# A change to a kernel

A Trainium2 kernel in Tile. Each change is traced through the code before it is run; then its result is given, and at the end why.

## The inputs

From the reference program:

~~~python
kernel_name = 'mk_gnn_resnorm_d1_gnn_r8_7450f4'
_drawn_inputs = setup_inputs
def setup_inputs(seed: int=0):
    np.random.seed(seed)
    _w = jnp.asarray
    def _rec_inputs():
        import jax
        import jax.numpy as jnp
        _gk = jax.random.key(seed)
        x = -0.0002117 + 1 * jax.random.normal(jax.random.fold_in(_gk, 1), (12500, 256), jnp.float32)
        src = jax.random.randint(jax.random.fold_in(_gk, 2), (200000,), 0, 12500, jnp.int32)
        dst = jnp.minimum((12500 * jax.random.uniform(jax.random.fold_in(_gk, 3), (200000,)) ** 2.0).astype(jnp.int32), 99999)
        _o = jnp.argsort(dst, stable=True)
        src = src[_o]
        dst = dst[_o]
        return (x, src, dst)
    x, src, dst = _rec_inputs()
    def _L0_gnn_setup():
        import jax, jax.numpy as jnp
        import numpy as np
        N_NODES = 12500
        N_EDGES = 200000
        D_FEAT = 256
        HIDDEN = 256
        OUT = 256
        def _glorot(key, shape):
            fan_in, fan_out = shape
            lim = np.sqrt(6.0 / (fan_in + fan_out))
            return jax.random.uniform(key, shape, jnp.float32, -lim, lim)
        def _sage_conv(x, src, dst, W_l, b_l, W_r):
            msgs = x[src]
            agg = jax.ops.segment_sum(msgs, dst, num_segments=N_NODES)
            deg = jax.ops.segment_sum(jnp.ones((src.shape[0],), x.dtype), dst, num_segments=N_NODES)
            mean = agg / jnp.maximum(deg, 1.0)[:, None]
            return mean @ W_l + b_l + x @ W_r
        key = jax.random.key(seed)
        ks = jax.random.split(key, 8)
        x = jax.random.normal(ks[0], (N_NODES, D_FEAT), jnp.float32)
        edge_index = jax.random.randint(ks[1], (2, N_EDGES), 0, N_NODES, jnp.int64)
        return {'x': x, 'edge_index': edge_index, 'W1_l': _glorot(ks[2], (D_FEAT, HIDDEN)), 'b1': jnp.zeros((HIDDEN,), jnp.float32), 'W1_r': _glorot(ks[3], (D_FEAT, HIDDEN)), 'W2_l': _glorot(ks[4], (HIDDEN, HIDDEN)), 'b2': jnp.zeros((HIDDEN,), jnp.float32), 'W2_r': _glorot(ks[5], (HIDDEN, HIDDEN)), 'W3': _glorot(ks[6], (HIDDEN, OUT)), 'b3': jnp.zeros((OUT,), jnp.float32)}
    _L0_gnn_all = _L0_gnn_setup()
    _L0_gnn_in = {k: v for k, v in _L0_gnn_all.items() if k in ('W1_l', 'b1', 'W1_r', 'W2_l', 'b2', 'W2_r', 'W3', 'b3')}
    del _L0_gnn_all
    return {'x': x, 'src': src, 'dst': dst, 'L0_gnn_W1_l': _L0_gnn_in['W1_l'], 'L0_gnn_b1': _L0_gnn_in['b1'], 'L0_gnn_W1_r': _L0_gnn_in['W1_r'], 'L0_gnn_W2_l': _L0_gnn_in['W2_l'], 'L0_gnn_b2': _L0_gnn_in['b2'], 'L0_gnn_W2_r': _L0_gnn_in['W2_r'], 'L0_gnn_W3': _L0_gnn_in['W3'], 'L0_gnn_b3': _L0_gnn_in['b3']}
def setup_inputs(seed=0):
    import zlib
    import numpy as np
    out = dict(_drawn_inputs(seed))
    spreads = {'L0_gnn_b1': (0.0, 0.1), 'L0_gnn_b2': (0.0, 0.1), 'L0_gnn_b3': (0.0, 0.1)}
    factors = {}
    for name, (base, spread) in spreads.items():
        noise = np.random.default_rng([zlib.crc32(name.encode()), seed]).standard_normal(out[name].shape)
        drawn = base * np.exp(spread * noise) if base else spread * noise
        out[name] = jnp.asarray(drawn.astype(out[name].dtype))
    for name, factor in factors.items():
        out[name] = (out[name] * factor).astype(out[name].dtype)
    return out
~~~

## The kernel

This version passes the check below. Parts that the changes do not touch are left out, as marked.

~~~python
from contextlib import ExitStack
import concourse.bass as bass
import concourse.tile as tile
from concourse import mybir
from concourse._compat import with_exitstack
F32 = mybir.dt.float32
BF16 = mybir.dt.bfloat16
I32 = mybir.dt.int32
U16 = mybir.dt.uint16
AF = mybir.ActivationFunctionType
OP = mybir.AluOpType
PSUM = bass.MemoryType.PSUM
DRAM = bass.MemoryType.DRAM
DVE = mybir.EngineType.DVE
P = 128
LN_EPS = 1e-5
def kernel_body(tc, x, src, dst, w1l, b1, w1r, w2l, b2, w2r, w3, b3, out):
    args = (x, src, dst, w1l, b1, w1r, w2l, b2, w2r, w3, b3, out)
    flag = tc.nc.dram_tensor("unfit_d", (1, 1), I32).ap()
    by_runs(tc, *args, flag)
    with tc.tile_pool(name="flag", bufs=1) as pool:
        unfit_i = pool.tile([1, 1], I32, name="unfit_i")
        tc.nc.sync.dma_start(unfit_i, flag)
        unfit = tc.nc.values_load(
            unfit_i[0:1, 0:1], min_val=0, max_val=1,
            skip_runtime_bounds_check_because="it is clamped to 0..1 where it is made")
    with tc.If(unfit > 0):
        by_sorting(tc, *args)
@with_exitstack
def by_runs(
    ctx: ExitStack,
    tc: tile.TileContext,
    x: bass.AP,
    src: bass.AP,
    dst: bass.AP,
    w1l: bass.AP,
    b1: bass.AP,
    w1r: bass.AP,
    w2l: bass.AP,
    b2: bass.AP,
    w2r: bass.AP,
    w3: bass.AP,
    b3: bass.AP,
    out: bass.AP,
    flag: bass.AP,
):
    nc = tc.nc
    N, D = x.shape
    E = src.shape[0]
    NB = -(-N // P)
    NC = D // P
    G, W = 4, 32
    NT = -(-E // P)
# ... lines 54 to 59 stand in the diff
    h_d = dram.tile([NB * P, D], F32, name="h_d")
    src_t = consts.tile([P, CH * P], I32, name="src_t")
    lo_t = consts.tile([P, CH * P], BF16, name="lo_t")
    lo2 = consts.tile([P, NG], F32, name="lo2")
    base = consts.tile([1, NG], I32, name="base")
    ident = consts.tile([P, P], F32, name="ident")
    lane = consts.tile([P, P], F32, name="lane")
    ones = consts.tile([P, P], F32, name="ones")
    with tc.tile_pool(name="setup", bufs=1) as su, \
            tc.tile_pool(name="setup_ps", bufs=2, space=PSUM) as su_ps:
        def edges(a, first, name, fill):
            t = su.tile([P, CH, P], I32, name=name)
            nc.vector.memset(t[:, CH - 1], fill)
            n = E - first
            whole = (CH - 1) * P * P
            nc.sync.dma_start(t[:, :CH - 1], a[first:first + whole].rearrange(
                "(c p l) -> p c l", p=P, l=P))
            rows = (n - whole) // P
            if rows:
                nc.sync.dma_start(t[:rows, CH - 1], a[first + whole:first + whole + rows * P].rearrange(
                    "(p l) -> p l", l=P))
            rest = n - whole - rows * P
            if rest:
                nc.sync.dma_start(t[rows:rows + 1, CH - 1, :rest], a[None, E - rest:E])
            return t
        src_i = edges(src, 0, "src_i", 0)
        dst_i = edges(dst, 0, "dst_i", FAR)
        nxt_i = edges(dst, 1, "nxt_i", FAR)
        f4_i = su.tile([G, NG], I32, name="f4_i")
        nc.vector.memset(f4_i, 0)
        whole = (NT // G) * G
        with nc.allow_non_contiguous_dma(reason="one edge of each tile"):
            nc.scalar.dma_start(f4_i[:, :NT // G], dst[0:whole * P].rearrange(
                "(g j l) -> j g l", j=G, l=P)[:, :, 0])
            if NT > whole:
                left = NT - whole
                nc.scalar.dma_start(
                    f4_i[0:left, NT // G:NG],
                    dst[whole * P:whole * P + (left - 1) * P + 1:P][:, None])
        diff = su.tile([P, P], I32, name="diff")
# ... lines 100 to 105 stand in the diff
        nc.vector.memset(ones, 1.0)
        def columns(t, to, name):
            for c0 in range(0, CH, 4):
                n = min(4, CH - c0)
                ps = su_ps.tile([P, 4, P], F32, name=name + "_ps", tag="col")
                for c in range(n):
                    nc.tensor.transpose(ps[:, c], t[:, c0 + c], ident)
                nc.vector.tensor_copy(to[:, c0 * P:(c0 + n) * P],
                                      ps[:, :n].rearrange("p c l -> p (c l)"))
        src_f = su.tile([P, CH, P], F32, name="src_f")
        nc.vector.tensor_copy(src_f, src_i)
        columns(src_f, src_t, "src")
        dst_f = su.tile([P, CH, P], F32, name="dst_f")
        nc.vector.tensor_copy(dst_f, dst_i)
        first = su.tile([P, CH], F32, name="first")
        nc.vector.tensor_copy(first, dst_i[:, :, 0])
        rel = su.tile([P, CH, P], F32, name="rel")
        nc.vector.tensor_tensor(rel, dst_f, first.unsqueeze(2).to_broadcast([P, CH, P]),
                                op=OP.subtract)
        columns(rel, lo_t, "lo")
        f4 = su.tile([G, NG], F32, name="f4")
        nc.vector.tensor_copy(f4, f4_i)
        nc.vector.tensor_scalar(base, f4_i[0:1], float(N - 1), None, op0=OP.min)
        sel = su.tile([G, P], F32, name="sel")
        quarter = su.tile([G, P], I32, name="quarter")
        nc.gpsimd.iota(quarter, pattern=[[1, P]], base=0, channel_multiplier=-W)
        q_f = su.tile([G, P], F32, name="q_f")
        nc.vector.tensor_copy(q_f, quarter)
        q_ge = su.tile([G, P], F32, name="q_ge")
        nc.vector.tensor_scalar(q_ge, q_f, 0.0, None, op0=OP.is_ge)
        nc.vector.scalar_tensor_tensor(sel, q_f, float(W), q_ge, op0=OP.is_lt, op1=OP.mult)
        sel0 = su.tile([1, P], F32, name="sel0")
        nc.vector.memset(sel0, -1.0)
        place = su_ps.tile([P, NG], F32, name="place", bufs=1)
        nc.tensor.matmul(place, lhsT=sel, rhs=f4, start=True, stop=False)
        nc.tensor.matmul(place, lhsT=sel0, rhs=f4[0:1], start=False, stop=True)
        within = su.tile([P, 1], I32, name="within")
        nc.vector.tensor_scalar(within, part, W - 1, None, op0=OP.bitwise_and)
# ... lines 144 to 151 stand in the diff
        nc.vector.scalar_tensor_tensor(scr, dst_f, 0.0, nxt_f, op0=OP.add, op1=OP.is_gt,
                                       accum_out=bad[:, 0:1])
        known = su.tile([P, CH, P], F32, name="known")
        nc.vector.tensor_scalar(known, dst_f, float(N), None, op0=OP.is_lt)
        nc.vector.scalar_tensor_tensor(scr, rel, float(W), known, op0=OP.is_ge, op1=OP.mult,
                                       accum_out=bad[:, 1:2])
        scr2 = su.tile([P, NG], F32, name="scr2")
        nc.vector.tensor_scalar(scr2, lo2, float(P), 0.0, op0=OP.is_ge, op1=OP.add,
                                accum_out=bad[:, 2:3])
        few = (1 << 16) // (P * G) - 2
        if NG > few:
# ... lines 163 to 169 stand in the diff
        unfit = su.tile([1, 1], I32, name="unfit")
        nc.vector.tensor_scalar(unfit, n_bad, 1.0, None, op0=OP.min)
        nc.sync.dma_start(flag, unfit)
    def weight(w, name):
        t = consts.tile([P, NC, w.shape[1]], F32, name=name)
        nc.scalar.dma_start(t, w.rearrange("(c p) f -> p c f", p=P))
# ... lines 176 to 186 stand in the diff
    NP = NB * P + P
    sums = keep.tile([P, NC, NP], F32, name="sums")
    nc.vector.memset(sums, 0.0)
    degs = keep.tile([1, NP], U16, name="degs")
    nc.vector.memset(degs, 0.0)
    rdeg = keep.tile([P, NB], F32, name="rdeg")
    NGOT = 4
    DW = D + 8
    got = []
    for i in range(NGOT):
        g = keep.tile([P, G, DW], F32, name=f"got{i}")
        nc.vector.memset(g[:, :, D:D + 1], 1.0)
        got.append(g)
    work = ctx.enter_context(tc.tile_pool(name="work", bufs=2))
    agg_ps = ctx.enter_context(tc.tile_pool(name="agg_ps", bufs=2, space=PSUM))
# ... lines 202 to 209 stand in the diff
                _, at = nc.values_load_multi_w_load_instructions(
                    base[0:1, t:t + n], engines=[DVE], min_val=0, max_val=N - 1,
                    skip_runtime_bounds_check_because="destinations are nodes, and clamped")
            g = got[t % NGOT]
            for j in range(G):
# ... lines 215 to 232 stand in the diff
                                 start=True, stop=True)
            own = sums[:, :, bass.ds(at[t % REGS], P)]
            if width > D:
                nc.tensor.matmul(sum_ps[0:1, NC], lhsT=some[:, D:D + 1], rhs=two,
                                 start=True, stop=True)
# ... lines 238 to 332 stand in the diff
    tc: tile.TileContext,
    x: bass.AP,
    src: bass.AP,
    dst: bass.AP,
    w1l: bass.AP,
    b1: bass.AP,
    w1r: bass.AP,
    w2l: bass.AP,
    b2: bass.AP,
    w2r: bass.AP,
    w3: bass.AP,
    b3: bass.AP,
    out: bass.AP,
):
    nc = tc.nc
    N, D = x.shape
    E = src.shape[0]
    NB = -(-N // P)
    NC = D // P
    EP = max(p for p in range(1, P + 1) if E % p == 0)
    EC = E // EP
    NT = (E + NB * (P - 1)) // P
    NCHUNK = next(c for c in (4, 2, 1) if EC % c == 0)
    CW = EC // NCHUNK
    NONE = 128
    FAR = float((1 << 23) + P - 1)
    assert D % P == 0 and D + 1 <= 512 and NB <= P and P * NT < (1 << 23)
    consts = ctx.enter_context(tc.tile_pool(name="consts", bufs=1))
    dram = ctx.enter_context(tc.tile_pool(name="dram", bufs=1, space=DRAM))
    edges_d = dram.tile([P * NT, 1], I32, name="edges_d")
    h_d = dram.tile([NB * P, D], F32, name="h_d")
    edges_sb = consts.tile([P, NT], I32, name="edges_sb")
    rows = consts.tile([P, NT], I32, name="rows")
    lo_f = consts.tile([P, NT], F32, name="lo_f")
    block = consts.tile([1, NT], I32, name="block")
    diff = consts.tile([P, P], I32, name="diff")
    nc.gpsimd.iota(diff, pattern=[[1, P]], base=0, channel_multiplier=-1)
    lane = consts.tile([P, P], F32, name="lane")
    nc.gpsimd.iota(lane, pattern=[[1, P]], base=0, channel_multiplier=0,
                   allow_small_or_imprecise_dtypes=True)
    ident = consts.tile([P, P], F32, name="ident")
    nc.vector.tensor_scalar(ident, diff, 0.0, None, op0=OP.is_equal)
    ones = consts.tile([P, P], F32, name="ones")
    nc.vector.memset(ones, 1.0)
    def weight(w, name):
        t = consts.tile([P, NC, w.shape[1]], F32, name=name)
        nc.scalar.dma_start(t, w.rearrange("(c p) f -> p c f", p=P))
        return t
    w1l_sb, w1r_sb = weight(w1l, "w1l_sb"), weight(w1r, "w1r_sb")
    w2l_sb, w2r_sb, w3_sb = weight(w2l, "w2l_sb"), weight(w2r, "w2r_sb"), weight(w3, "w3_sb")
    b1_sb = consts.tile([1, D], F32, name="b1_sb")
    nc.scalar.dma_start(b1_sb, b1[None, :])
    b3_sb = consts.tile([1, D], F32, name="b3_sb")
    nc.scalar.dma_start(b3_sb, b3[None, :])
    b2_sb = consts.tile([P, NC], F32, name="b2_sb")
    with nc.allow_non_contiguous_dma(reason="a bias, one element per partition"):
        nc.scalar.dma_start(b2_sb, b2.rearrange("(c p) -> p c", p=P))
    eps = consts.tile([P, 1], F32, name="eps")
    nc.vector.memset(eps, LN_EPS)
    def after(later, earlier, reason):
        tc.add_manual_dep(later.ins, earlier.ins.name, mybir.DependencyInfo(
            mybir.DependencyClass.Sync, mybir.DependencyReason.DATA), reason=reason)
    with tc.tile_pool(name="sort", bufs=1) as sort, \
            tc.tile_pool(name="scan", bufs=3) as scan, \
            tc.tile_pool(name="sort_ps", bufs=1, space=PSUM) as sort_ps:
        dst_i = sort.tile([EP, EC], I32, name="dst_i")
        nc.sync.dma_start(dst_i, dst.rearrange("(p c) -> p c", p=EP))
        src_i = sort.tile([EP, EC], I32, name="src_i")
        nc.sync.dma_start(src_i, src.rearrange("(p c) -> p c", p=EP))
        nc.vector.memset(edges_sb, NONE)
        fill = nc.sync.dma_start(edges_d.rearrange("(p t) one -> p (t one)", p=P), edges_sb)
        hi_i = sort.tile([EP, EC], I32, name="hi_i")
        nc.vector.tensor_scalar(hi_i, dst_i, 7, None, op0=OP.logical_shift_right)
        hi = sort.tile([EP, EC], BF16, name="hi")
        nc.vector.tensor_copy(hi, hi_i)
        lo_i = sort.tile([EP, EC], I32, name="lo_i")
        nc.vector.tensor_scalar(lo_i, dst_i, P - 1, None, op0=OP.bitwise_and)
        packed = sort.tile([EP, EC], I32, name="packed")
        nc.vector.scalar_tensor_tensor(packed, src_i, 256.0, lo_i, op0=OP.mult, op1=OP.add)
        hist = sort.tile([EP, NB], F32, name="hist")
        for k in range(NB):
            eq = scan.tile([EP, EC], BF16, name="eq_all")
            nc.vector.tensor_scalar(eq, hi, float(k), 0.0, op0=OP.is_equal, op1=OP.add,
                                    accum_out=hist[:, k:k + 1])
        before = sort.tile([P, P], F32, name="before")
        nc.vector.tensor_scalar(before, diff, 0.0, None, op0=OP.is_gt)
        upto = sort.tile([P, P], F32, name="upto")
        nc.vector.tensor_scalar(upto, diff, 0.0, None, op0=OP.is_ge)
        def n_tiles(counts_ps, shape, name):
            f = sort.tile(shape, F32, name=name + "_f")
            nc.vector.tensor_scalar(f, counts_ps, float(P - 1), None, op0=OP.add)
# ... lines 424 to 431 left out
        nc.tensor.matmul(counts, lhsT=ones[:EP, :EP], rhs=hist, start=True, stop=True)
        earlier = sort_ps.tile([EP, NB], F32, name="earlier")
        nc.tensor.matmul(earlier, lhsT=before[:EP, :EP], rhs=hist, start=True, stop=True)
        tiles = n_tiles(counts, [EP, NB], "tiles")
        ends = sort.tile([EP, NB], F32, name="ends")
        nc.vector.tensor_tensor_scan(ends, ones[:EP, :NB], tiles, 0.0, op0=OP.mult, op1=OP.add)
        starts = sort.tile([EP, NB], F32, name="starts")
        nc.vector.tensor_sub(starts, ends, tiles)
        slots = sort.tile([EP, NB], F32, name="slots")
        nc.vector.tensor_scalar(slots, starts, float(P), -1.0, op0=OP.mult, op1=OP.add)
# ... lines 442 to 444 left out
        nc.tensor.matmul(counts_t, lhsT=hist, rhs=ones[:EP, :1], start=True, stop=True)
# ... lines 446 to 450 left out
        tile_no = sort.tile([NB, NT], F32, name="tile_no")
        nc.gpsimd.iota(tile_no, pattern=[[1, NT]], base=0, channel_multiplier=0,
                       allow_small_or_imprecise_dtypes=True)
        past = sort.tile([NB, NT], F32, name="past")
        nc.vector.tensor_scalar(past, tile_no, ends_t, None, op0=OP.is_ge)
        for t0 in range(0, NT, 512):
            n = min(512, NT - t0)
            block_ps = sort_ps.tile([1, 512], F32, name="block_ps")
            nc.tensor.matmul(block_ps[:, :n], lhsT=ones[:NB, :1], rhs=past[:, t0:t0 + n],
                             start=True, stop=True)
            nc.vector.tensor_scalar(block[:, t0:t0 + n], block_ps[:, :n], float(NB - 1), None,
# ... lines 462 to 465 left out
        for c in range(NCHUNK):
            c0 = c * CW
            slot = scan.tile([EP, CW], F32, name="slot", bufs=2)
            nc.vector.memset(slot, FAR)
            for k in range(NB):
                eq = scan.tile([EP, CW], BF16, name="eq")
                nc.vector.tensor_scalar(eq, hi[:, c0:c0 + CW], float(k), None, op0=OP.is_equal)
                run = scan.tile([EP, CW], F32, name="run")
                nc.vector.tensor_tensor_scan(run, ones_b, eq, last[:, k:k + 1], op0=OP.mult,
                                             op1=OP.add)
                nc.vector.copy_predicated(slot, eq.bitcast(U16), run)
                if c + 1 < NCHUNK:
                    nc.scalar.copy(last[:, k:k + 1], run[:, CW - 1:CW])
            slot_i = scan.tile([EP, CW], I32, name="slot_i", bufs=2)
            nc.vector.tensor_copy(slot_i, slot)
            slot_t = scan.tile([EP, CW], I32, name="slot_t", bufs=2)
            nc.vector.tensor_scalar(slot_t, slot_i, 7, None, op0=OP.logical_shift_right)
            slot_l = scan.tile([EP, CW], I32, name="slot_l", bufs=2)
            nc.vector.tensor_scalar(slot_l, slot_i, P - 1, None, op0=OP.bitwise_and)
            place = scan.tile([EP, CW], I32, name="place", bufs=2)
            nc.vector.scalar_tensor_tensor(place, slot_l, float(NT), slot_t, op0=OP.mult,
                                           op1=OP.add)
            for j in range(CW):
                s = nc.gpsimd.indirect_dma_start(
# ... lines 490 to 492 left out
                    bounds_check=P * NT - 1, oob_is_err=False)
# ... lines 494 to 496 left out
                scatters.append(s)
        sorted_in = nc.sync.dma_start(edges_sb, edges_d.rearrange("(p t) one -> p (t one)", p=P))
# ... lines 499 to 501 left out
        lo_all = sort.tile([P, NT], I32, name="lo_all")
        nc.vector.tensor_scalar(lo_all, edges_sb, 255, None, op0=OP.bitwise_and)
        nc.vector.tensor_copy(lo_f, lo_all)
    keep = ctx.enter_context(tc.tile_pool(name="keep", bufs=1))
    sums = keep.tile([P, NB, D + 1], F32, name="sums")
    nc.vector.memset(sums, 0.0)
    rdeg = keep.tile([P, NB], F32, name="rdeg")
    NG = 12
    got = []
    for i in range(NG):
        g = keep.tile([P, D + 1], F32, name=f"got{i}")
        nc.vector.memset(g[:, D:D + 1], 1.0)
        got.append(g)
    work = ctx.enter_context(tc.tile_pool(name="work", bufs=2))
    hot = ctx.enter_context(tc.tile_pool(name="hot", bufs=4))
    agg_ps = ctx.enter_context(tc.tile_pool(name="agg_ps", bufs=3, space=PSUM))
    tr_ps = ctx.enter_context(tc.tile_pool(name="tr_ps", bufs=2, space=PSUM))
    mm_ps = ctx.enter_context(tc.tile_pool(name="mm_ps", bufs=1, space=PSUM))
    REGS = 8
    def aggregate(table, width):
        at = []
        for t in range(NT):
            if t % REGS == 0:
                n = min(REGS, NT - t)
                _, at = nc.values_load_multi_w_load_instructions(
                    block[0:1, t:t + n], engines=[DVE], min_val=0, max_val=NB - 1,
                    skip_runtime_bounds_check_because="block is clamped to 0..NB-1 where it is made")
            g = got[t % NG]
            nc.gpsimd.indirect_dma_start(
                out=g[:, :D], out_offset=None, in_=table,
                in_offset=bass.IndirectOffsetOnAxis(ap=rows[:, t:t + 1], axis=0))
            one = hot.tile([P, P], F32, name="one")
            nc.vector.tensor_scalar(one, lane, lo_f[:, t:t + 1], None, op0=OP.is_equal)
            ps = agg_ps.tile([P, D + 1], F32, name="ps")
            nc.tensor.matmul(ps[:, :width], lhsT=one, rhs=g[:, :width], start=True, stop=True)
            own = sums[:, bass.ds(at[t % REGS], 1), :width].rearrange("p b f -> p (b f)")
            nc.vector.tensor_add(own, own, ps[:, :width])
    def load_rows(table, n_rows, b0, nb, name):
        t = work.tile([P, 2, D], F32, name=name)
        full = min(nb, (n_rows - b0 * P) // P)
        if full:
            nc.sync.dma_start(t[:, :full], table[b0 * P:(b0 + full) * P, :].rearrange(
                "(b p) f -> p b f", p=P))
        if full < nb:
            left = n_rows - (b0 + full) * P
            nc.vector.memset(t[:, full], 0.0)
            nc.sync.dma_start(t[:left, full], table[(b0 + full) * P:n_rows, :])
        return t
    def transposed(t, nb, name):
        ps = tr_ps.tile([P, NC, 2, P], F32, name=name + "_ps", tag="tr")
        for c in range(NC):
            for b in range(nb):
                nc.tensor.transpose(ps[:, c, b], t[:, b, c * P:(c + 1) * P], ident)
        s = work.tile([P, NC, 2, P], F32, name=name, tag=name if name == "h2_t" else "own_t")
        nc.any.tensor_copy(s[:, :, :nb], ps[:, :, :nb])
        return s
    def means(b0, nb):
        m = work.tile([P, 2, D], F32, name="mean")
        for b in range(nb):
            nc.scalar.activation(m[:, b], sums[:, b0 + b, :D], AF.Copy,
                                 scale=rdeg[:, b0 + b:b0 + b + 1])
        return transposed(m, nb, "mean_t")
    pairs = [(b0, min(2, NB - b0)) for b0 in range(0, NB, 2)]
    aggregate(x, D + 1)
    deg = work.tile([P, NB], F32, name="deg", bufs=1)
    nc.vector.tensor_scalar(deg, sums[:, :, D], 1.0, None, op0=OP.max)
    nc.vector.reciprocal(rdeg, deg)
    for b0, nb in pairs:
        x_t = transposed(load_rows(x, N, b0, nb, "x_sb"), nb, "x_t")
        mean_t = means(b0, nb)
        nc.gpsimd.memset(sums[:, b0:b0 + nb, :D], 0.0)
        h = work.tile([P, 2, D], F32, name="h")
        for b in range(nb):
            ps = mm_ps.tile([P, D], F32, name="h_ps", bufs=2)
            nc.tensor.matmul(ps, lhsT=ones[:1, :], rhs=b1_sb, start=True, stop=False)
            for c in range(NC):
                nc.tensor.matmul(ps, lhsT=x_t[:, c, b], rhs=w1r_sb[:, c], start=False, stop=False)
            for c in range(NC):
                nc.tensor.matmul(ps, lhsT=mean_t[:, c, b], rhs=w1l_sb[:, c], start=False,
                                 stop=c == NC - 1)
            nc.scalar.activation(h[:, b], ps, AF.Relu)
        nc.sync.dma_start(h_d[b0 * P:(b0 + nb) * P, :].rearrange("(b p) f -> p b f", p=P), h[:, :nb])
    aggregate(h_d, D)
    for b0, nb in pairs:
        h_t = transposed(load_rows(h_d, NB * P, b0, nb, "h"), nb, "h_t")
        x_sb = load_rows(x, N, b0, nb, "x_sb")
        mean_t = means(b0, nb)
        n = nb * P
        flat = [t.rearrange("p c b n -> p c (b n)") for t in (mean_t, h_t)]
        ps = mm_ps.tile([P, NC, 2 * P], F32, name="h2_ps")
        h2_t = work.tile([P, NC, 2 * P], F32, name="h2_t")
        for o in range(NC):
            for i, (t, w) in enumerate(zip(flat[::-1], (w2r_sb, w2l_sb))):
                for c in range(NC):
                    nc.tensor.matmul(ps[:, o, :n], lhsT=w[:, c, o * P:(o + 1) * P], rhs=t[:, c, :n],
                                     start=i == 0 and c == 0, stop=i == 1 and c == NC - 1)
            nc.scalar.activation(h2_t[:, o, :n], ps[:, o, :n], AF.Relu, bias=b2_sb[:, o:o + 1])
        z = work.tile([P, 2, D], F32, name="z")
        mv = work.tile([P, 2, 2], F32, name="mv")
        for b in range(nb):
            y = mm_ps.tile([P, D], F32, name="h_ps", bufs=2)
            nc.tensor.matmul(y, lhsT=ones[:1, :], rhs=b3_sb, start=True, stop=False)
            for c in range(NC):
                nc.tensor.matmul(y, lhsT=h2_t[:, c, b * P:(b + 1) * P], rhs=w3_sb[:, c],
                                 start=False, stop=c == NC - 1)
            nc.vector.tensor_add(z[:, b], y, x_sb[:, b])
            stats = work.tile([P, 6], F32, name="stats")
            nc.vector.bn_stats(stats, z[:, b])
            nc.vector.bn_aggr(mv[:, b], stats)
        std = work.tile([P, 2], F32, name="std")
        nc.scalar.activation(std[:, :nb], mv[:, :nb, 1], AF.Sqrt, bias=eps)
        rstd = work.tile([P, 2], F32, name="rstd")
        nc.vector.reciprocal(rstd[:, :nb], std[:, :nb])
        o = z
        for b in range(nb):
            nc.vector.tensor_scalar(o[:, b], z[:, b], mv[:, b, 0:1], rstd[:, b:b + 1],
                                    op0=OP.subtract, op1=OP.mult)
        full = min(nb, (N - b0 * P) // P)
        if full:
            nc.sync.dma_start(out[b0 * P:(b0 + full) * P, :].rearrange("(b p) f -> p b f", p=P),
                              o[:, :full])
        if full < nb:
            left = N - (b0 + full) * P
            nc.sync.dma_start(out[(b0 + full) * P:N, :], o[:left, full])
_INS = ["x", "src", "dst", "L0_gnn_W1_l", "L0_gnn_b1", "L0_gnn_W1_r", "L0_gnn_W2_l", "L0_gnn_b2",
        "L0_gnn_W2_r", "L0_gnn_W3", "L0_gnn_b3"]
def kernel(**inputs):
# ... lines 629 to 635 left out
    for name in _INS:
        a = _np.ascontiguousarray(inputs[name])
        arrays[f"in_{name}_dram"] = a
        args.append(nc.dram_tensor(f"in_{name}_dram", a.shape, _mybir.dt.from_np(a.dtype), kind="ExternalInput").ap())
    shape = inputs["x"].shape
    args.append(nc.dram_tensor("out_0_dram", shape, _mybir.dt.float32, kind="ExternalOutput").ap())
# ... lines 642 to 645 left out
~~~

## The check

Each version is built for the chip and then run in the instruction-level simulator with its race detector on. The run must end, and the outputs must be finite and agree with the reference within bounds. A version can fail by a data race, a semaphore race, a deadlock, NaN or inf, wrong values, a read of memory that it has not written, or a refusal by the build. The simulator fills memory that was never written with NaN and refuses most reads of bytes that still belong to an earlier tile. Tile gives a tile its slot at its first write; tiles of one tag take their slots in the order in which the code first writes them, while other ready work may be reordered; a deadlock over slots is found when the kernel is built.

## Change 1, to the kernel above

~~~diff
--- before.py
+++ after.py
@@ -54,6 +54,7 @@
     NG = -(-NT // G)
     CH = -(-NT // P)
     FAR = 1 << 20
+    SLACK = 8
     assert D % P == 0 and E % 2 == 0 and G * W == P
     consts = ctx.enter_context(tc.tile_pool(name="consts", bufs=1))
     dram = ctx.enter_context(tc.tile_pool(name="dram", bufs=1, space=DRAM))
@@ -100,6 +101,9 @@
         nc.gpsimd.iota(diff, pattern=[[1, P]], base=0, channel_multiplier=-1)
         nc.gpsimd.iota(lane, pattern=[[1, P]], base=0, channel_multiplier=0,
                        allow_small_or_imprecise_dtypes=True)
+        fours = su.tile([1, NG], F32, name="fours")
+        nc.gpsimd.iota(fours, pattern=[[1, NG]], base=0, channel_multiplier=0,
+                       allow_small_or_imprecise_dtypes=True)
         part = su.tile([P, 1], I32, name="part")
         nc.gpsimd.iota(part, pattern=[[1, 1]], base=0, channel_multiplier=1)
         nc.vector.tensor_scalar(ident, diff, 0.0, None, op0=OP.is_equal)
@@ -144,8 +148,8 @@
         within_f = su.tile([P, 1], F32, name="within_f")
         nc.vector.tensor_copy(within_f, within)
         nc.vector.tensor_scalar(lo2, place, within_f, None, op0=OP.add)
-        bad = su.tile([P, 4], F32, name="bad")
-        nc.vector.memset(bad[:, 3:4], 0.0)
+        bad = su.tile([P, 5], F32, name="bad")
+        nc.vector.memset(bad[:, 3:5], 0.0)
         scr = su.tile([P, CH, P], F32, name="scr")
         nxt_f = su.tile([P, CH, P], F32, name="nxt_f")
         nc.vector.tensor_copy(nxt_f, nxt_i)
@@ -163,7 +167,14 @@
             scr3 = su.tile([1, NG], F32, name="scr3")
             nc.vector.scalar_tensor_tensor(scr3[:, :NG - few], f4[0:1, :NG - few], 0.0, f4[0:1, few:],
                                            op0=OP.add, op1=OP.is_equal, accum_out=bad[0:1, 3:4])
-        bad_ps = su_ps.tile([1, 4], F32, name="bad_ps", bufs=1)
+        gone = su.tile([1, NG], F32, name="gone")
+        nc.vector.tensor_scalar(gone, fours, float(G) / NT, -float(SLACK) / NT, op0=OP.mult, op1=OP.add)
+        nc.vector.tensor_scalar(gone, gone, 0.0, None, op0=OP.max)
+        nc.vector.tensor_tensor(gone, gone, gone, op=OP.mult)
+        scr4 = su.tile([1, NG], F32, name="scr4")
+        nc.vector.scalar_tensor_tensor(scr4, gone, float(N), f4[0:1], op0=OP.mult, op1=OP.is_gt,
+                                       accum_out=bad[0:1, 4:5])
+        bad_ps = su_ps.tile([1, 5], F32, name="bad_ps", bufs=1)
         nc.tensor.matmul(bad_ps, lhsT=ones[:, :1], rhs=bad, start=True, stop=True)
         n_bad = su.tile([1, 1], F32, name="n_bad")
         nc.vector.tensor_reduce(n_bad, bad_ps, axis=mybir.AxisListType.X, op=OP.add)
@@ -176,11 +187,11 @@
         return t
     w1l_sb, w1r_sb = weight(w1l, "w1l_sb"), weight(w1r, "w1r_sb")
     w2l_sb, w2r_sb, w3_sb = weight(w2l, "w2l_sb"), weight(w2r, "w2r_sb"), weight(w3, "w3_sb")
-    def bias(b, name):
-        t = consts.tile([1, D], F32, name=name)
-        nc.scalar.dma_start(t, b[None, :])
-        return t
-    b1_sb, b2_sb, b3_sb = bias(b1, "b1_sb"), bias(b2, "b2_sb"), bias(b3, "b3_sb")
+    biases = consts.tile([P, 3, D], F32, name="biases")
+    for i, b in enumerate((b1, b2, b3)):
+        nc.scalar.dma_start(biases[:, i], b[None, :].to_broadcast([P, D]))
+    zeros = consts.tile([P, NC, P], F32, name="zeros")
+    nc.vector.memset(zeros, 0.0)
     eps = consts.tile([P, 1], F32, name="eps")
     nc.vector.memset(eps, LN_EPS)
     keep = ctx.enter_context(tc.tile_pool(name="keep", bufs=1))
@@ -202,8 +213,37 @@
     tr_ps = ctx.enter_context(tc.tile_pool(name="tr_ps", bufs=2, space=PSUM))
     mm_ps = ctx.enter_context(tc.tile_pool(name="mm_ps", bufs=2, space=PSUM))
     REGS = 8
-    def aggregate(table, width):
+    def select(t):
+        one = work.tile([P, G, W], F32, name="one", bufs=4)
+        nc.vector.tensor_tensor(
+            one, lo_t[:, t * G:(t + 1) * G].unsqueeze(2).to_broadcast([P, G, W]),
+            lane[:, :W].unsqueeze(1).to_broadcast([P, G, W]), op=OP.is_equal)
+        two = work.tile([P, P], F32, name="two", bufs=4)
+        nc.vector.tensor_scalar(two, lane, lo2[:, t:t + 1], None, op0=OP.is_equal)
+        return one, two
+    def left_after(t):
+        if t == NG - 1:
+            return NB
+        gone = N * (max(G * (t + 1) - SLACK, 0) / NT) ** 2 - 1
+        return min(max(int(gone // P), 0), NB)
+    AHEAD = 2
+    def layer(table, width, block, n_pieces):
+        queue = []
+        def advance(i):
+            p, left = queue[i]
+            next(p)
+            queue[i] = p, left - 1
+            if left == 1:
+                del queue[i]
+        def begin(n):
+            nonlocal begun
+            while begun < n:
+                queue.append((block(begun), n_pieces))
+                advance(len(queue) - 1)
+                begun += 1
         at = []
+        chosen = [select(t) for t in range(min(AHEAD, NG))]
+        begun = 0
         for t in range(NG):
             if t % REGS == 0:
                 n = min(REGS, NG - t)
@@ -215,18 +255,19 @@
                 nc.gpsimd.indirect_dma_start(
                     out=g[:, j, :D], out_offset=None, in_=table,
                     in_offset=bass.IndirectOffsetOnAxis(ap=src_t[:, t * G + j:t * G + j + 1], axis=0))
-            one = work.tile([P, G, W], F32, name="one", bufs=4)
-            nc.vector.tensor_tensor(
-                one, lo_t[:, t * G:(t + 1) * G].unsqueeze(2).to_broadcast([P, G, W]),
-                lane[:, :W].unsqueeze(1).to_broadcast([P, G, W]), op=OP.is_equal)
-            two = work.tile([P, P], F32, name="two", bufs=4)
-            nc.vector.tensor_scalar(two, lane, lo2[:, t:t + 1], None, op0=OP.is_equal)
+            if t + AHEAD < NG:
+                chosen.append(select(t + AHEAD))
+            one, two = chosen[t]
             part_ps = agg_ps.tile([P, D + 1], F32, name="part_ps")
             for j in range(G):
                 nc.tensor.matmul(part_ps[j * W:(j + 1) * W, :width], lhsT=one[:, j],
                                  rhs=g[:, j, :width], start=True, stop=True)
             some = work.tile([P, D + 1], F32, name="some", bufs=3)
             nc.scalar.copy(some[:, :width], part_ps[:, :width])
+            if t:
+                begin(left_after(t - 1))
+            for _ in range(-(-sum(left for _, left in queue) // 3)):
+                advance(0)
             sum_ps = agg_ps.tile([P, NC + 1, P], F32, name="sum_ps")
             for c in range(NC):
                 nc.tensor.matmul(sum_ps[:, c], lhsT=some[:, c * P:(c + 1) * P], rhs=two,
@@ -238,95 +279,91 @@
                 deg = degs[:, bass.ds(at[t % REGS], P)]
                 nc.vector.tensor_add(deg, deg, sum_ps[0:1, NC])
             nc.vector.tensor_add(own, own, sum_ps[:, :NC])
-    def load_rows(table, n_rows, b0, nb, name):
-        t = work.tile([P, 2, D], F32, name=name)
-        full = min(nb, (n_rows - b0 * P) // P)
-        if full:
-            nc.sync.dma_start(t[:, :full], table[b0 * P:(b0 + full) * P, :].rearrange(
-                "(b p) f -> p b f", p=P))
-        if full < nb:
-            left = n_rows - (b0 + full) * P
-            nc.vector.memset(t[:, full], 0.0)
-            nc.sync.dma_start(t[:left, full], table[(b0 + full) * P:n_rows, :])
+        begin(NB)
+        while queue:
+            for i in reversed(range(len(queue))):
+                advance(i)
+    def load_rows(table, n_rows, b, name):
+        t = work.tile([P, D], F32, name=name, bufs=3)
+        n = min(P, n_rows - b * P)
+        if n < P:
+            nc.vector.memset(t, 0.0)
+        nc.sync.dma_start(t[:n], table[b * P:b * P + n, :])
         return t
-    def transposed(t, nb, name):
-        ps = tr_ps.tile([P, NC, 2, P], F32, name=name + "_ps", tag="tr")
+    def transposed(t, ps, name):
         for c in range(NC):
-            for b in range(nb):
-                nc.tensor.transpose(ps[:, c, b], t[:, b, c * P:(c + 1) * P], ident)
-        s = work.tile([P, NC, 2, P], F32, name=name, tag=name if name == "h2_t" else "own_t")
-        nc.any.tensor_copy(s[:, :, :nb], ps[:, :, :nb])
+            nc.tensor.transpose(ps[:, c], t[:, c * P:(c + 1) * P], ident)
+        s = work.tile([P, NC, P], F32, name=name)
+        nc.scalar.copy(s, ps[:, :NC])
         return s
-    def sage(own_t, b0, nb, wl, wr, b_sb, name):
-        h = work.tile([P, 2, D], F32, name=name, tag="h")
-        for b in range(nb):
-            n0 = (b0 + b) * P
-            ps = mm_ps.tile([P, 2, D], F32, name="sage_ps")
-            for c in range(NC):
-                nc.tensor.matmul(ps[:, 0], lhsT=sums[:, c, n0:n0 + P], rhs=wl[:, c],
-                                 start=c == 0, stop=c == NC - 1)
-            nc.tensor.matmul(ps[:, 1], lhsT=ones[:1, :], rhs=b_sb, start=True, stop=False)
-            for c in range(NC):
-                nc.tensor.matmul(ps[:, 1], lhsT=own_t[:, c, b], rhs=wr[:, c], start=False,
-                                 stop=c == NC - 1)
-            one = work.tile([P, D], F32, name="own_part")
-            nc.scalar.copy(one, ps[:, 1])
-            pre = work.tile([P, D], F32, name="pre")
-            nc.vector.scalar_tensor_tensor(pre, ps[:, 0], rdeg[:, b0 + b:b0 + b + 1], one,
-                                           op0=OP.mult, op1=OP.add)
-            nc.scalar.activation(h[:, b], pre, AF.Relu)
-        return h
-    pairs = [(b0, min(2, NB - b0)) for b0 in range(0, NB, 2)]
-    aggregate(x, D + 1)
-    deg_ps = tr_ps.tile([P, NB], F32, name="deg_ps", tag="tr")
-    for b0 in range(0, NB, 2):
-        nb = min(2, NB - b0)
-        deg_f = work.tile([1, 2 * P], F32, name="deg_f")
-        nc.vector.tensor_copy(deg_f[:, :nb * P], degs[:, b0 * P:(b0 + nb) * P])
-        for b in range(nb):
-            nc.tensor.matmul(deg_ps[:, b0 + b:b0 + b + 1], lhsT=deg_f[:, b * P:(b + 1) * P],
-                             rhs=ones[0:1, 0:1], start=True, stop=True)
-    deg = work.tile([P, NB], F32, name="deg", bufs=1)
-    nc.vector.tensor_scalar(deg, deg_ps, 1.0, None, op0=OP.max)
-    nc.vector.reciprocal(rdeg, deg)
-    for b0, nb in pairs:
-        x_t = transposed(load_rows(x, N, b0, nb, "x_sb"), nb, "x_t")
-        h = sage(x_t, b0, nb, w1l_sb, w1r_sb, b1_sb, "h")
-        nc.gpsimd.memset(sums[:, :, b0 * P:(b0 + nb) * P], 0.0)
-        nc.sync.dma_start(h_d[b0 * P:(b0 + nb) * P, :].rearrange("(b p) f -> p b f", p=P), h[:, :nb])
-    aggregate(h_d, D)
-    for b0, nb in pairs:
-        h_t = transposed(load_rows(h_d, NB * P, b0, nb, "h_sb"), nb, "h_t")
-        x_sb = load_rows(x, N, b0, nb, "x_sb")
-        h2 = sage(h_t, b0, nb, w2l_sb, w2r_sb, b2_sb, "h2")
-        h2_t = transposed(h2, nb, "h2_t")
-        z = work.tile([P, 2, D], F32, name="z")
-        mv = work.tile([P, 2, 2], F32, name="mv")
-        for b in range(nb):
-            y = mm_ps.tile([P, 2, D], F32, name="sage_ps")
-            nc.tensor.matmul(y[:, 0], lhsT=ones[:1, :], rhs=b3_sb, start=True, stop=False)
-            for c in range(NC):
-                nc.tensor.matmul(y[:, 0], lhsT=h2_t[:, c, b], rhs=w3_sb[:, c],
-                                 start=False, stop=c == NC - 1)
-            nc.vector.tensor_add(z[:, b], y[:, 0], x_sb[:, b])
-            stats = work.tile([P, 6], F32, name="stats")
-            nc.vector.bn_stats(stats, z[:, b])
-            nc.vector.bn_aggr(mv[:, b], stats)
-        std = work.tile([P, 2], F32, name="std")
-        nc.scalar.activation(std[:, :nb], mv[:, :nb, 1], AF.Sqrt, bias=eps)
-        rstd = work.tile([P, 2], F32, name="rstd")
-        nc.vector.reciprocal(rstd[:, :nb], std[:, :nb])
-        o = z
-        for b in range(nb):
-            nc.vector.tensor_scalar(o[:, b], z[:, b], mv[:, b, 0:1], rstd[:, b:b + 1],
-                                    op0=OP.subtract, op1=OP.mult)
-        full = min(nb, (N - b0 * P) // P)
-        if full:
-            nc.sync.dma_start(out[b0 * P:(b0 + full) * P, :].rearrange("(b p) f -> p b f", p=P),
-                              o[:, :full])
-        if full < nb:
-            left = N - (b0 + full) * P
-            nc.sync.dma_start(out[(b0 + full) * P:N, :], o[:left, full])
+    def sage(own_t, b, wl, wr, bias, name):
+        ps = mm_ps.tile([P, 2, D], F32, name="sage_ps")
+        for c in range(NC):
+            nc.tensor.matmul(ps[:, 0], lhsT=sums[:, c, b * P:(b + 1) * P], rhs=wl[:, c],
+                             start=c == 0, stop=c == NC - 1)
+        yield None
+        for c in range(NC):
+            nc.tensor.matmul(ps[:, 1], lhsT=own_t[:, c], rhs=wr[:, c], start=c == 0,
+                             stop=c == NC - 1)
+        own = work.tile([P, D], F32, name="own")
+        nc.vector.tensor_add(own, ps[:, 1], bias)
+        pre = work.tile([P, D], F32, name="pre")
+        nc.vector.scalar_tensor_tensor(pre, ps[:, 0], rdeg[:, b:b + 1], own, op0=OP.mult, op1=OP.add)
+        h = work.tile([P, D], F32, name=name)
+        nc.scalar.activation(h, pre, AF.Relu)
+        yield h
+    def first_block(b):
+        x_sb = load_rows(x, N, b, "x_sb")
+        ps = tr_ps.tile([P, NC + 1, P], F32, name="tr_ps")
+        deg_f = work.tile([1, P], F32, name="deg_f")
+        nc.vector.tensor_copy(deg_f, degs[:, b * P:(b + 1) * P])
+        yield True
+        nc.tensor.matmul(ps[:, NC, 0:1], lhsT=deg_f, rhs=ones[0:1, 0:1], start=True, stop=True)
+        deg = work.tile([P, 1], F32, name="deg")
+        nc.vector.tensor_scalar(deg, ps[:, NC, 0:1], 1.0, None, op0=OP.max)
+        nc.vector.reciprocal(rdeg[:, b:b + 1], deg)
+        x_t = transposed(x_sb, ps, "own_t")
+        yield True
+        for h in sage(x_t, b, w1l_sb, w1r_sb, biases[:, 0], "h"):
+            if h is None:
+                yield True
+        nc.scalar.copy(sums[:, :, b * P:(b + 1) * P], zeros)
+        nc.sync.dma_start(h_d[b * P:(b + 1) * P, :], h)
+        yield True
+    def last_block(b):
+        h_sb = load_rows(h_d, NB * P, b, "h_sb")
+        x_sb = load_rows(x, N, b, "x_sb")
+        yield True
+        h_t = transposed(h_sb, tr_ps.tile([P, NC + 1, P], F32, name="tr_ps"), "own_t")
+        yield True
+        for h2 in sage(h_t, b, w2l_sb, w2r_sb, biases[:, 1], "h"):
+            if h2 is None:
+                yield True
+        xb = work.tile([P, D], F32, name="xb")
+        nc.vector.tensor_add(xb, x_sb, biases[:, 2])
+        yield True
+        h2_t = transposed(h2, tr_ps.tile([P, NC + 1, P], F32, name="tr_ps"), "h2_t")
+        yield True
+        y = mm_ps.tile([P, 2, D], F32, name="sage_ps")
+        for c in range(NC):
+            nc.tensor.matmul(y[:, 0], lhsT=h2_t[:, c], rhs=w3_sb[:, c], start=c == 0, stop=c == NC - 1)
+        z = work.tile([P, D], F32, name="z")
+        nc.vector.tensor_add(z, y[:, 0], xb)
+        stats = work.tile([P, 6], F32, name="stats")
+        nc.vector.bn_stats(stats, z)
+        mv = work.tile([P, 2], F32, name="mv")
+        nc.vector.bn_aggr(mv, stats)
+        std = work.tile([P, 1], F32, name="std")
+        nc.scalar.activation(std, mv[:, 1:2], AF.Sqrt, bias=eps)
+        rstd = work.tile([P, 1], F32, name="rstd")
+        nc.vector.reciprocal(rstd, std)
+        nc.vector.tensor_scalar(z, z, mv[:, 0:1], rstd, op0=OP.subtract, op1=OP.mult)
+        n = min(P, N - b * P)
+        nc.sync.dma_start(out[b * P:b * P + n, :], z[:n])
+        yield True
+    with tc.manual_schedule(engines={mybir.EngineType.PE}):
+        layer(x, D + 1, first_block, 4)
+        layer(h_d, D, last_block, 6)
 @with_exitstack
 def by_sorting(
     ctx: ExitStack,
~~~

### Trace

1. Diff in order.
- Setup: `SLACK = 8`, new `fours` [1, NG], `bad` widened from 4 to 5 columns, new `gone` and `scr4`, `bad_ps` [1, 5].
- Constants: `biases` [P, 3, D] and `zeros` [P, NC, P] replace three [1, D] tiles.
- Aggregation: `select` is hoisted two trips ahead (`one`, `two`, bufs=4). `left_after`, `layer`, `begin` and `advance` interleave the block generators with the edge loop.
- Blocks: one block per generator. `x_sb` and `h_sb` have bufs=3; `own_t`, `own`, `pre`, `h`, `deg_f` and others take the pool's 2.
- PSUM tags: `tr_ps` (2) and `sage_ps` in `mm_ps` (2).
- `tc.manual_schedule(engines={PE})` wraps both layers.

2. Setup numbers. E=200000, N=12500 and D=256 give NT=1563, NG=391, NB=98, NC=2. `fours` counts 0..390, and `gone` is ((4t-8)/1563)^2 clamped at 0. `gone*N > f4[0]` counts groups whose first destination lies too low. Column 4 is zeroed by `memset(bad[:, 3:5], 0.0)`, and row 0 is overwritten by the accumulator. `bad_ps` sums all five columns, so every element it reads is written. Operands are fp32 in SBUF on VectorE, and iota writes SBUF only. This part is legal.

3. Does `left_after` let a block finish before all its sums are in? On trip t, `begin(left_after(t - 1))` uses N*((4t-8)/NT)^2 - 1, the same bound that the flag tests for the first edge of group t. Destinations are sorted, so later windows start at or above it. The minus 1 covers rounding. Where the bound does not hold, `unfit` selects `by_sorting`. The guessed order is therefore guarded. At u=0.75 the spread is near 18 nodes against a slack near 96.

4. PSUM space. `part_ps` takes 1028 B, one bank, twice. `sum_ps` takes 3*128*4=1536 B, one bank, twice. `tr_ps` has two banks and `sage_ps`, at 2*256*4=2048 B, has two. That totals 8 banks and fits exactly. There is no third slot for `sage_ps`.

5. Accumulation flags. In `sage`, group `ps[:, 0]` is closed before `ps[:, 1]` starts in the same bank. The Trainium skill's PSUM page says `first_mm` clears bits and not data, so the finished half survives. In `tr_ps` the degree column is a complete one-matmul group before the transposes. Values are safe.

6. Pieces. `first_block` yields four times: load; degree and transpose; the first half of `sage` (first write of `sage_ps`); the second half, `pre`, `h` and the store. `last_block` yields six times: load; transpose; first half; second half with `xb`; `h2_t`; `y` and output. These match the arguments 4 and 6. In both, the `sage_ps` tile made in `sage` is first written in piece 3 and last read, by `pre`, in piece 4. Piece 4's PE matmuls `ps[:, 1]` must run before that read.

7. Early trips of layer 1. At t=0 nothing begins. `left_after` is 0 while gone is below 128, and then rises by less than 0.5 block per trip (at most about 64 nodes), so begins lie at least two trips apart. Each begin adds 3 pieces left, and each trip advances ceil(S/3) on the oldest block. Starting from S=0: 3, 2, 1. Starting from 1: 4, 2, 1. At most two blocks are in the queue, and `advance(0)` serves the older one first, so `sage_ps` is written and released in order. There is no cycle mid-loop.

8. Last trips. `left_after(t-1)` in blocks: t=386: 12070.9/128=94.30, so 94; t=387: 94.80, so 94; t=388: 95.29, so 95; t=389: 95.78, so 95; t=390: 12323.7/128=96.28, so 96. Blocks 93, 94 and 95 begin at t=386, 388 and 390.
- At t=388 the queue [93:1, 94:3] has S=4, and two advances leave [94:2].
- At t=389 one advance leaves [94:1].
- At t=390 block 95 begins, [94:1, 95:3] has S=4, and two advances leave [95:2]. Block 95 has done pieces 1 and 2.

9. Tail of layer 1. `begin(NB)` runs piece 1 of blocks 96 and 97, leaving the queue [95:2, 96:3, 97:3]. Then `for i in reversed(range(len(queue)))` advances the newest first.
- Round 1: 97 piece 2, 96 piece 2, 95 piece 3. Block 95 takes one `sage_ps` slot.
- Round 2: 97 piece 3 takes the other slot. 96 piece 3 needs a third. Only then comes 95 piece 4.

Could either slot come free earlier? Block 95's slot is released after `pre`, which reads `own`, computed from `ps[:, 1]`, written by the PE matmuls of 95 piece 4. Block 97's slot needs its piece 4, in round 3. Both stand after 96 piece 3 in code order.

10. Does the PE order bind? `manual_schedule(engines={PE})` keeps PE in the written order, by its name and its argument; its implementation is not printed. The Trainium skill says MATMULs start and complete in program order, so the hardware does not reorder them either. The PE then stands at block 96's first `sage_ps` matmul, waiting for a release that needs a later PE matmul. That is a closed cycle over slots. If PE could still be reordered by the scheduler, 95 piece 4 would go first and the cycle would vanish; this is the one doubt.

11. Layer 2 for comparison. Five pieces are left per begin; with gaps of two trips S before a begin settles at 2: 7, 4, 2. At t=390, [94:2, 95:5] with three advances leaves [95:4], again pieces 1 and 2 done. The tail [95:4, 96:5, 97:5] repeats the same pattern: 95 piece 3, 97 piece 3, 96 piece 3, 95 piece 4. The same cycle exists there.

12. `own_t` in that tail also has three live tiles on two slots (95, 97, 96). Its writer is `nc.scalar.copy`, and block 96's copy waits for 95 piece 4. The PE transposes into `tr_ps` have two slots, so this alone would block no PE instruction before 95 piece 4. It is harmless by itself.

13. Other places. `select` keeps three `one`/`two` pairs live on 4 slots. `zeros` is written before use, and `scalar.copy` to `sums` follows the sage reads through tile tracking. `h_d` is fully written by 98 blocks before the loads of layer 2. The padding rows of the last `x_sb` are zeroed before its DMA. `biases[:, i]` is filled by a broadcast source, which a DMA may repeat.

14. Weighing. Values, flags, bounds and space close. The slot cycle on `sage_ps` in the tail of layer 1 depends only on N, E and constants, not on data, and it would be met when the build schedules the PE stream. The forecast is a deadlock found at build.

Verdict before the run: it deadlocks (chance of passing: 10 in 100).

### Result

The version deadlocked.

~~~text
DeadlockException: Deadlock detected!
Tile h_sb_17526 (needed by I-17527, InstDMACopy from kernel.py::291) is waiting for a slot of tag 'h_sb' (without tag= or offset=, a tile's tag is its name) of pool 'work' (bufs=3); all of that tag's slots are held by h_sb_16235, h_sb_16770, h_sb_17153.
Tile one_15059 (needed by I-15060, InstTensorTensor from kernel.py::218) is waiting for a slot of tag 'one' (without tag= or offset=, a tile's tag is its name) of pool 'work' (bufs=4); all of that tag's slots are held by one_14968, one_14972, one_15005, one_15032.
Tile two_15061 (needed by I-15062, InstTensorScalarPtr from kernel.py::222) is waiting for a slot of tag 'two' (without tag= or offset=, a tile's tag is its name) of pool 'work' (bufs=4); all of that tag's slots are held by two_14970, two_14974, two_15007, two_15034.
Tile own_t_14927 (needed by I-14928, InstTensorCopy from kernel.py::297) is waiting for a slot of tag 'own_t' (without tag= or offset=, a tile's tag is its name) of pool 'work' (bufs=2); all of that tag's slots are held by own_t_14894, own_t_14919.
Tile sage_ps_14935 (needed by I-14936, InstMatmult from kernel.py::302) is waiting for a slot of tag 'sage_ps' (without tag= or offset=, a tile's tag is its name) of pool 'mm_ps' (bufs=2); all of that tag's slots are held by sage_ps_14929, sage_ps_14932.
Tile xb_17217 (needed by I-17218, InstTensorTensor from kernel.py::343) is waiting for a slot of tag 'xb' (without tag= or offset=, a tile's tag is its name) of pool 'work' (bufs=2); all of that tag's slots are held by xb_16282, xb_16817.
Tile x_sb_18105 (needed by I-18106, InstDMACopy from kernel.py::291) is waiting for a slot of tag 'x_sb' (without tag= or offset=, a tile's tag is its name) of pool 'work' (bufs=3); all of that tag's slots are held by x_sb_17155, x_sb_17528, x_sb_17830.
If the tiles on a line above must be live at the same time, raise bufs= for their tag or give some of them another tag.
  line 679, in kernel: with _tile.TileContext(nc) as tc:
~~~

## Trying a fix

Step 9 found it: sage_ps_14935, needed by I-14936, is block 96's tile, and sage_ps_14929 and sage_ps_14932 are those of blocks 95 and 97. Step 12's own_t_14927 waits likewise. The drain must finish the oldest block before a newer one takes its slots, in both layers.

~~~diff
--- before.py
+++ after.py
@@ -282,6 +282,5 @@
         begin(NB)
         while queue:
-            for i in reversed(range(len(queue))):
-                advance(i)
+            advance(0)
     def load_rows(table, n_rows, b, name):
         t = work.tile([P, D], F32, name=name, bufs=3)
~~~

Each `sage_ps` tile is now last read, in code order, before the next block writes its own, and `own_t`, `h` and `tr_ps` follow block order too. After `begin(NB)` three `x_sb` tiles fit bufs=3; block 95 has used its `deg_f`, so two remain. No space is added, and step 11's layer 2 tail closes likewise. The remaining risk is a race or value fault that the build's deadlock hid. Chance of passing: 85 in 100.

The patched version passed the check.

The run confirms that the patched version builds and passes the check, though it was not run on a chip. The patch cures the fault in both layers and gives up the interleaving of blocks on PE in the final drain. The cause's "must finish the oldest block" is too strong: two `sage_ps` slots admit two blocks, if no third is first written before piece 4 of one of them. The new `// 3` pacing inside the edge loop is untouched.

## Why change 1 failed

The deciding rule comes from the tag's slot count and the order of the code: with PE held to written order, when a `sage_ps` tile is first written while the earlier ones hold all slots, the matmuls that let `pre` free one of those must stand before that write. Before the change, `sage` ran each block's matmuls and `pre` through before the next block's first write, so the written order could always go on.

On a chip. The build stops while the instructions are being ordered, so no program exists and nothing reaches a chip.

The trace in hindsight. The forecast was right, by the right cause. Steps 8 to 10 decided it, and they hold. Step 10 rested on a reading of `manual_schedule`, whose implementation is not printed; the deadlock over `sage_ps` agrees with that reading. The message also lists the `own_t` wait of step 12. The second layer's tail, step 11, had no separate report; the patched version drains it oldest first as well, and passes.

To carry over. When block generators are interleaved and PE is held to written order, write out the piece order of the drain loop with the real leftovers. For each tag whose tiles PE writes or waits for, in PSUM or SBUF, count at each first write the tiles whose freeing still needs a later PE instruction. With the new tile they must not exceed `bufs`, if PE cannot reach that instruction before the new tile has its slot.
